# A change to a kernel

A Trainium2 kernel in Tile. Each change is traced through the code before it is run; then its result is given, and at the end why.

## The inputs

From the reference program:

~~~python
kernel_name = 'mk_conv_preact_d2_conv_nchw128_7b6f99'
~~~

The reference program's inputs, by name, type and shape:

~~~text
x: float32 [16, 128, 64, 64]
L0_conv_w_is: float32 [512, 128]
L0_conv_b_is: float32 [512]
L0_conv_w_ss: float32 [512, 128, 2]
L0_conv_b_ss: float32 [512]
L1_conv_pre_w: float32 [4, 128]
L1_conv_pre_b: float32 [4]
L1_conv_q_weights: float32 [2, 4, 3]
L1_conv_post_w: float32 [128, 4]
L1_conv_post_b: float32 [128]
~~~

## The kernel

This version passes the check below.

~~~python
import math
from contextlib import ExitStack
import numpy as np
import concourse.bass as bass
import concourse.tile as tile
from concourse import mybir
from concourse.masks import make_identity
from concourse._compat import with_exitstack
F32 = mybir.dt.float32
AF = mybir.ActivationFunctionType
ALU = mybir.AluOpType
PSUM = bass.MemoryType.PSUM
P = 128
NB = 16
NH = 64
NW = 64
SLOTS = 32
PAIRS = SLOTS // 2
NC = PAIRS * NB
RING = 40
ROWS = 4
BLOCK = ROWS * NW
CHUNK = 2 * BLOCK
EARLY = 24
LEAST = 128
AHEAD = RING - SLOTS
BAND = NW + 1
NSTEP = BAND + NW + SLOTS - 1
EPS = 1e-5
ROUND = 12582912.0
TWO_PI = float(np.nextafter(np.float32(2.0 * math.pi), np.float32(0.0)))
GO, GF, GI, GG = 0, 1, 2, 3
FUNC = {GO: AF.Sigmoid, GF: AF.Sigmoid, GI: AF.Sigmoid, GG: AF.Tanh}
ORDER = (GF, GI, GG, GO)
def constants():
    group = np.kron(np.eye(32), np.full((4, 4), 0.25))
    signs = [(1, 1 - 2 * (s >> 2 & 1), 1 - 2 * (s >> 1 & 1), 1 - 2 * (s & 1)) for s in range(8)]
    bits = np.array([[i >> (3 - w) & 1 for w in range(4)] for i in range(16)])
    expand = np.zeros((16, 16))
    angle = np.zeros((4, 16))
    shift = np.zeros((16, 1))
    for s, sg in enumerate(signs):
        for j in range(16):
            n = int(np.dot(sg, bits[j])) % 4
            expand[2 * s, j] = (1, 0, -1, 0)[n] / 8
            expand[2 * s + 1, j] = (0, 1, 0, -1)[n] / 8
        angle[:, 2 * s] = angle[:, 2 * s + 1] = np.array(sg) / 4
        shift[2 * s] = 0.25
    mask = np.kron(np.eye(8), np.ones((16, 1)))
    src = np.arange(16)
    for w in range(4):
        c, t = 8 >> w, 8 >> ((w + 2) % 4)
        src = np.array([src[i ^ t] if i & c else src[i] for i in range(16)])
    sign = np.zeros((4, 16))
    for i in range(16):
        sign[:, src[i]] = 1 - 2 * bits[i]
    wide = np.concatenate([group, np.tile(expand, (8, 1)), mask, np.tile(shift, (8, 1))], axis=1)
    four = np.concatenate([angle, np.tile(angle, (1, 8)), np.tile(sign, (1, 8))], axis=1)
    return wide.astype(np.float32), four.astype(np.float32)
@with_exitstack
def kernel_body(
    ctx: ExitStack,
    tc: tile.TileContext,
    x: bass.AP,
    w_is: bass.AP,
    b_is: bass.AP,
    w_ss: bass.AP,
    b_ss: bass.AP,
    pre_w: bass.AP,
    pre_b: bass.AP,
    q_weights: bass.AP,
    post_w: bass.AP,
    post_b: bass.AP,
    wide: bass.AP,
    four: bass.AP,
    out: bass.AP,
):
    nc = tc.nc
    xv = x.rearrange("b c h w -> b c (h w)")
    ov = out.rearrange("b c h w -> b c (h w)")
    const = ctx.enter_context(tc.tile_pool(name="const", bufs=1))
    dram = ctx.enter_context(tc.tile_pool(name="dram", bufs=1, space=bass.MemoryType.DRAM))
    ring = const.tile([P, RING // ROWS, NB, BLOCK], F32, name="ring")
    NLOW = NH - RING
    low = dram.tile([NB, P, NLOW * NW], F32, name="low")
    wide_sb = const.tile([P, 153], F32, name="wide_sb")
    group = wide_sb[:, 0:128]
    expand = wide_sb[:, 128:144]
    mask = wide_sb[:, 144:152]
    shift = wide_sb[:, 152:153]
    mean1 = const.tile([P, NB], F32, name="mean1")
    rstd1 = const.tile([P, NB], F32, name="rstd1")
    mean2 = const.tile([P, NB], F32, name="mean2")
    rstd2 = const.tile([P, NB], F32, name="rstd2")
    NG2 = NH // 4
    stats = const.tile([P, NB, NG2, 6], F32, name="stats")
    w_theta = const.tile([P, 128], F32, name="w_theta")
    w_image = const.tile([P, NB, 48], F32, name="w_image")
    b_image = const.tile([P, NB], F32, name="b_image")
    b_theta = const.tile([P, 1], F32, name="b_theta")
    w_amp = const.tile([P, 2, 128], F32, name="w_amp")
    w_out = const.tile([P, 128], F32, name="w_out")
    b_out = const.tile([P, 1], F32, name="b_out")
    def block(r):
        return (r + AHEAD if r < SLOTS else r - SLOTS) // ROWS
    def channel_stats(mv, b, n):
        nc.vector.bn_aggr(mv[:, b, :], stats[:, b, 0:n].rearrange("p g s -> p (g s)"))
    def finish_stats(pool, psum, mv, mean, rstd, which):
        ps = psum.tile([P, NB], F32, name=f"gm{which}", tag="small")
        nc.tensor.matmul(ps, lhsT=group, rhs=mv[:, :, 0], start=True, stop=True)
        nc.vector.tensor_copy(mean, ps)
        var = pool.tile([P, NB], F32, name=f"var{which}", tag="gn_var")
        nc.vector.tensor_sub(var, mv[:, :, 0], mean)
        nc.vector.tensor_mul(var, var, var)
        nc.vector.tensor_add(var, var, mv[:, :, 1])
        ps = psum.tile([P, NB], F32, name=f"gv{which}", tag="small")
        nc.tensor.matmul(ps, lhsT=group, rhs=var, start=True, stop=True)
        nc.vector.tensor_scalar_add(var, ps, EPS)
        sd = pool.tile([P, NB], F32, name=f"sd{which}", tag="gn_sd")
        nc.scalar.activation(sd, var, AF.Sqrt)
        r0 = pool.tile([P, NB], F32, name=f"r0{which}", tag="gn_r0")
        nc.vector.reciprocal(r0, sd)
        nc.vector.tensor_mul(sd, r0, r0)
        nc.vector.tensor_mul(sd, sd, var)
        nc.vector.tensor_scalar(sd, sd, -0.5, 1.5, ALU.mult, ALU.add)
        nc.vector.tensor_mul(rstd, r0, sd)
    with ExitStack() as scan:
        wpool = scan.enter_context(tc.tile_pool(name="wpool", bufs=1))
        wxT = wpool.tile([P, 512], F32, name="wxT")
        w0T = wpool.tile([P, 512], F32, name="w0T")
        w1T = wpool.tile([P, 512], F32, name="w1T")
        wsT = wpool.tile([P, 512], F32, name="wsT")
        bias = wpool.tile([P, 4], F32, name="bias")
        hinv = wpool.tile([P, NH], F32, name="hinv")
        cinv = wpool.tile([P, NH], F32, name="cinv")
        small = scan.enter_context(tc.tile_pool(name="small", bufs=2))
        gates = scan.enter_context(tc.tile_pool(name="gates", bufs=1))
        ps_small = scan.enter_context(tc.tile_pool(name="ps_small", bufs=1, space=PSUM))
        def inv_step(j):
            ps = ps_small.tile([P, 4], F32, name=f"inv_ps{j}", tag="small")
            for g in range(4):
                nc.tensor.matmul(
                    ps[:, g : g + 1],
                    lhsT=wsT[:, g * 128 : (g + 1) * 128],
                    rhs=hinv[:, j : j + 1],
                    start=True,
                    stop=True,
                )
            yield
            ac = small.tile([P, 4], F32, name=f"inv_a{j}", tag="inv_a")
            for g in ORDER:
                nc.scalar.activation(
                    ac[:, g : g + 1], ps[:, g : g + 1], FUNC[g], bias=bias[:, g : g + 1]
                )
            yield
            ig = small.tile([P, 2], F32, name=f"inv_i{j}", tag="inv_i")
            nc.gpsimd.tensor_mul(ig[:, 0:1], ac[:, GF : GF + 1], cinv[:, j : j + 1])
            nc.gpsimd.tensor_mul(ig[:, 1:2], ac[:, GI : GI + 1], ac[:, GG : GG + 1])
            nc.gpsimd.tensor_add(cinv[:, j + 1 : j + 2], ig[:, 0:1], ig[:, 1:2])
            th = small.tile([P, 1], F32, name=f"inv_t{j}", tag="inv_t")
            nc.scalar.activation(th, cinv[:, j + 1 : j + 2], AF.Tanh)
            yield
            nc.gpsimd.tensor_mul(hinv[:, j + 1 : j + 2], th, ac[:, GO : GO + 1])
        with ExitStack() as prep:
            pp = prep.enter_context(tc.tile_pool(name="prep", bufs=1))
            rest_pool = prep.enter_context(tc.tile_pool(name="rest", bufs=6))
            ps_prep = prep.enter_context(tc.tile_pool(name="ps_prep", bufs=2, space=PSUM))
            wx_n = pp.tile([P, 4, P], F32, name="wx_n")
            ws_n = pp.tile([P, 4, 2 * P], F32, name="ws_n")
            nc.scalar.dma_start(out=wx_n, in_=w_is.rearrange("(g o) c -> o g c", o=P))
            nc.scalar.dma_start(out=ws_n, in_=w_ss.rearrange("(g o) c k -> o g (c k)", o=P))
            b0 = pp.tile([P, 4], F32, name="b0")
            b1 = pp.tile([P, 4], F32, name="b1")
            nc.scalar.dma_start(out=b0, in_=b_is.rearrange("(g o) -> o g", o=P))
            nc.scalar.dma_start(out=b1, in_=b_ss.rearrange("(g o) -> o g", o=P))
            nc.scalar.dma_start(out=wide_sb, in_=wide)
            four_sb = pp.tile([4, 272], F32, name="four_sb")
            nc.scalar.dma_start(out=four_sb, in_=four)
            qw = pp.tile([P, 24], F32, name="qw")
            nc.scalar.dma_start(
                out=qw, in_=q_weights.rearrange("l w a -> (l w a)").partition_broadcast(P)
            )
            prew = pp.tile([4, P], F32, name="prew")
            preb = pp.tile([4, 1], F32, name="preb")
            postT = pp.tile([4, P], F32, name="postT")
            nc.scalar.dma_start(out=prew, in_=pre_w)
            nc.scalar.dma_start(out=preb, in_=pre_b.rearrange("(w one) -> w one", one=1))
            nc.scalar.dma_start(out=postT, in_=post_w.rearrange("o w -> w o"))
            nc.scalar.dma_start(out=b_out, in_=post_b.rearrange("(o one) -> o one", one=1))
            ident = pp.tile([P, P], F32, name="ident")
            make_identity(nc, ident)
            for g in range(4):
                for n, (dst, src) in enumerate(
                    ((wxT, wx_n[:, g, :]), (w0T, ws_n[:, g, 0::2]), (w1T, ws_n[:, g, 1::2]))
                ):
                    tp = ps_prep.tile([P, P], F32, name=f"tp{g}_{n}", tag="tp")
                    nc.tensor.transpose(tp, src, ident)
                    nc.scalar.copy(dst[:, g * 128 : (g + 1) * 128], tp)
            nc.vector.tensor_add(wsT, w0T, w1T)
            nc.vector.tensor_add(bias, b0, b1)
            nc.vector.memset(hinv[:, 0:1], 0.0)
            nc.vector.memset(cinv[:, 0:1], 0.0)
            q3 = qw.rearrange("p (n a) -> p a n", a=3)
            ang = pp.tile([P, 2, 3, 8], F32, name="ang")
            nc.vector.tensor_add(ang[:, 1, 0, :], q3[:, 0, :], q3[:, 2, :])
            nc.vector.tensor_sub(ang[:, 1, 1, :], q3[:, 0, :], q3[:, 2, :])
            nc.vector.tensor_copy(ang[:, 1, 2, :], q3[:, 1, :])
            nc.vector.tensor_scalar(
                ang[:, 0], ang[:, 1], 1.0 / (4.0 * math.pi), 0.25, ALU.mult, ALU.add
            )
            nc.vector.tensor_scalar_mul(ang[:, 1], ang[:, 1], 1.0 / (4.0 * math.pi))
            rnd = pp.tile([P, 2, 3, 8], F32, name="rnd")
            nc.vector.tensor_scalar(rnd, ang, ROUND, ROUND, ALU.add, ALU.subtract)
            nc.vector.tensor_sub(ang, ang, rnd)
            trig = pp.tile([P, 2, 3, 8], F32, name="trig")
            nc.scalar.activation(trig, ang, AF.Sin, scale=TWO_PI)
            co = gates.tile([P, 8, 8], F32, name="co")
            nc.vector.tensor_mul(co[:, 0], trig[:, 0, 0, :], trig[:, 0, 2, :])
            nc.vector.tensor_mul(co[:, 1], trig[:, 1, 0, :], trig[:, 0, 2, :])
            nc.vector.tensor_mul(co[:, 2], trig[:, 0, 1, :], trig[:, 1, 2, :])
            nc.vector.tensor_mul(co[:, 3], trig[:, 1, 1, :], trig[:, 1, 2, :])
            nc.vector.tensor_scalar_mul(co[:, 4:8], co[:, 0:4], -1.0)
            tp = ps_prep.tile([P, 16], F32, name="wt_ps", tag="tp")
            nc.tensor.matmul(tp, lhsT=prew, rhs=four_sb[:, 0:16], start=True, stop=True)
            nc.gpsimd.memset(w_image, 0.0)
            for j in range(8):
                nc.scalar.copy(w_theta[:, 16 * j : 16 * j + 16], tp)
            tp = ps_prep.tile([P, 1], F32, name="bt_ps", tag="tp")
            nc.tensor.matmul(tp, lhsT=four_sb[:, 16:144], rhs=preb, start=True, stop=True)
            nc.vector.tensor_add(b_theta, tp, shift)
            tp = ps_prep.tile([P, P], F32, name="wo_ps", tag="tp")
            nc.tensor.matmul(tp, lhsT=four_sb[:, 144:272], rhs=postT, start=True, stop=True)
            nc.scalar.copy(w_out, tp)
            cur = gates.tile([P, 2, 16], F32, name="amp_in")
            nc.vector.tensor_copy(cur[:, 0], expand)
            nc.vector.memset(cur[:, 1], 0.0)
            def rotate(s, l, w):
                d = gates.tile([P, 2, 16], F32, name=f"amp{l}{w}", tag=f"amp{w % 2}")
                n = 4 * l + w
                A, B, D, E, _nA, nB, nD, nE = (co[:, i, n : n + 1] for i in range(8))
                sv = s.rearrange("p c (h q l) -> p c h q l", q=2, l=8 >> w)
                dv = d.rearrange("p c (h q l) -> p c h q l", q=2, l=8 >> w)
                sm = s.rearrange("p c (h q l) -> p (c h) q l", q=2, l=8 >> w)
                dm = d.rearrange("p c (h q l) -> p (c h) q l", q=2, l=8 >> w)
                nc.vector.tensor_scalar_mul(d, s, A)
                def add(to, by, of):
                    nc.vector.scalar_tensor_tensor(to, of, by, to, ALU.mult, ALU.add)
                add(dm[:, :, 0], nD, sm[:, :, 1])
                add(dm[:, :, 1], D, sm[:, :, 0])
                for q in range(2):
                    add(dv[:, 0, :, q], (B, nB)[q], sv[:, 1, :, q])
                    add(dv[:, 1, :, q], (nB, B)[q], sv[:, 0, :, q])
                    add(dv[:, 0, :, q], E, sv[:, 1, :, 1 - q])
                    add(dv[:, 1, :, q], nE, sv[:, 0, :, 1 - q])
                return d
            def cnot(s, c, t):
                d = gates.tile([P, 2, 16], F32, name=f"cnot{c}", tag=f"amp{c % 2}")
                for ri in range(2):
                    sv = s[:, ri].rearrange("p (a b c d) -> p a b c d", a=2, b=2, c=2)
                    dv = d[:, ri].rearrange("p (a b c d) -> p a b c d", a=2, b=2, c=2)
                    def at(v, cv, tv):
                        k = [slice(None)] * 5
                        k[1 + c] = cv
                        if tv is not None:
                            k[1 + t] = tv
                        return v[tuple(k)]
                    nc.vector.tensor_copy(at(dv, 0, None), at(sv, 0, None))
                    nc.vector.tensor_copy(at(dv, 1, 0), at(sv, 1, 1))
                    nc.vector.tensor_copy(at(dv, 1, 1), at(sv, 1, 0))
                return d
            def circuit(cur):
                for w in range(4):
                    cur = rotate(cur, 0, w)
                    yield
                for w in range(4):
                    cur = cnot(cur, w, (w + 1) % 4)
                    yield
                for w in range(4):
                    cur = rotate(cur, 1, w)
                    yield
                flat = cur.rearrange("p c a -> p (c a)")
                for g in range(8):
                    nc.vector.tensor_scalar_mul(
                        w_amp[:, g // 4, 32 * (g % 4) : 32 * (g % 4) + 32], flat, mask[:, g : g + 1]
                    )
                yield
            steps = circuit(cur)
            mv1 = pp.tile([P, NB, 2], F32, name="mv1")
            done = 0
            for b in range(NB):
                n = SLOTS * NW
                for k0, k1, at in ((AHEAD // ROWS, RING // ROWS, 0), (0, AHEAD // ROWS, n)):
                    nc.sync.dma_start(
                        out=ring[:, k0:k1, b, :],
                        in_=xv[b, :, at : at + (k1 - k0) * BLOCK].rearrange("c (k n) -> c k n", n=BLOCK),
                    )
                of = [ring[:, k : k + 2, b, :] for k in range(0, RING // ROWS, 2)]
                for k in range(RING * NW, NH * NW, CHUNK):
                    rest = rest_pool.tile([P, CHUNK], F32, name=f"rest{b}_{k}", tag="rest")
                    nc.sync.dma_start(out=rest, in_=xv[b, :, k : k + CHUNK])
                    of.append(rest)
                for k, v in enumerate(of):
                    nc.vector.bn_stats(stats[:, b, k, :], v)
                channel_stats(mv1, b, len(of))
                while done * NB < EARLY * (b + 1):
                    for _ in inv_step(done):
                        pass
                    done += 1
            finish_stats(pp, ps_small, mv1, mean1, rstd1, 1)
        work = scan.enter_context(tc.tile_pool(name="work", bufs=1))
        ps_gate = scan.enter_context(tc.tile_pool(name="ps_gate", bufs=7, space=PSUM))
        hst = [work.tile([P, 2, NC], F32, name=f"hst{i}") for i in range(2)]
        cst = work.tile([P, 2, NC], F32, name="cst")
        xns = [work.tile([P, 2, NC], F32, name=f"xn{i}") for i in range(2)]
        dst = [work.tile([P, 2, NC], F32, name=f"diff{i}") for i in range(2)]
        edge = work.tile([P, NW, NB], F32, name="edge")
        none = work.tile([P, NB], F32, name="none")
        nc.gpsimd.memset(none, 0.0)
        for v in (*hst, cst, *xns, *dst):
            nc.gpsimd.memset(v, 0.0)
        origin = ring[:, 0, 0, 0:1]
        def active(t):
            return max(0, t - BAND - NW + 1), min(t + 1, SLOTS)
        def columns(t):
            lo, hi = active(t)
            return lo // 2 * NB, (hi + 1) // 2 * NB
        def wide(t):
            a, b = columns(t)
            a, b = max(0, min(a, b - LEAST)), max(b, min(NC, a + LEAST))
            return a, b
        def diagonal(t, band, q, j0, j1):
            j = j0
            while j < j1:
                odd = (j + AHEAD // 2 * (1 - band)) % 2
                n = 1 if odd or j + 1 == j1 else (j1 - j) // 2 * 2
                r = 2 * j + q + AHEAD * (1 - band)
                at = r // ROWS * NB * BLOCK + r % ROWS * NW + t - BAND * band - 2 * j - q
                dims = [[BLOCK, NB]]
                if n > 1:
                    dims = [[NB * BLOCK - ROWS, n // 2], [2 * NW - 2, 2]] + dims
                yield j, n, bass.AP(origin.tensor, origin.offset + at, [list(origin.ap[0])] + dims)
                j += n
        def slots(t, band):
            return max(0, t - BAND * band - NW + 1), min(SLOTS, t - BAND * band + 1)
        def over(v, n):
            if n == 1:
                return v
            return v.unsqueeze(1).unsqueeze(1).to_broadcast([P, n // 2, 2, NB])
        def by_pairs(v, q, j, n):
            v = v[:, q, j * NB : (j + n) * NB]
            return v if n == 1 else v.rearrange("p (k h i) -> p k h i", h=2, i=NB)
        def normalised(t):
            xn = xns[t % 2]
            for band in range(2):
                s0, s1 = slots(t, band)
                j0, j1 = max(0, s0 - 1 + s0 % 2) // 2, (s1 + 1) // 2
                for j, n, x0 in diagonal(t, band, 0, j0, j1):
                    nc.gpsimd.tensor_sub(by_pairs(xn, 0, j, n), x0, over(mean1, n))
                j0, j1 = s0 // 2, s1 // 2
                uppers = diagonal(t, band, 0, j0, j1)
                for (j, n, lower), (_, _, upper) in zip(diagonal(t, band, 1, j0, j1), uppers):
                    nc.gpsimd.tensor_sub(by_pairs(xn, 1, j, n), lower, upper)
            a, b = columns(t)
            v = xn[:, :, a:b].rearrange("p q (j i) -> p q j i", i=NB)
            n = (b - a) // NB
            r = rstd1.unsqueeze(1).unsqueeze(1).to_broadcast([P, 2, n, NB])
            nc.gpsimd.tensor_mul(v, v, r)
        def gate_ps(t):
            a, b = wide(t)
            ps = {}
            for g in ORDER:
                ps[g] = ps_gate.tile([P, 2, NC], F32, name=f"ps{t}_{g}", tag="gate")
                nc.tensor.matmul(
                    ps[g][:, :, a:b],
                    lhsT=wxT[:, g * 128 : (g + 1) * 128],
                    rhs=xns[t % 2][:, :, a:b],
                    start=True,
                    stop=True,
                )
            return ps
        def one_slot(v, s):
            j = s // 2 * NB
            return v[:, s % 2, j : j + NB]
        def begin(copy, v, s, of, r):
            copy(one_slot(v, s), of[:, r : r + 1].to_broadcast([P, NB]))
        def differences(t, now, diff):
            a, b = columns(t)
            nc.vector.tensor_sub(diff[:, 1, a:b], now[:, 1, a:b], now[:, 0, a:b])
            if a == 0:
                above = edge[:, t - BAND, :] if BAND <= t < BAND + NW else none
                nc.gpsimd.tensor_sub(diff[:, 0, 0:NB], above, now[:, 0, 0:NB])
            a1 = max(a, NB)
            if a1 < b:
                nc.gpsimd.tensor_sub(diff[:, 0, a1:b], now[:, 1, a1 - NB : b - NB], now[:, 0, a1:b])
        def residual(t, new):
            for band in range(2):
                s0, s1 = slots(t, band)
                for q in range(2):
                    j0, j1 = (s0 + 1 - q) // 2, (s1 + 1 - q) // 2
                    for j, n, x1 in diagonal(t, band, q, j0, j1):
                        nc.gpsimd.tensor_add(x1, x1, by_pairs(new, q, j, n))
            for g in range(NG2):
                if t == 4 * g + 3 + (NW - 1 if 4 * g < SLOTS else BAND + NW - 1 - SLOTS):
                    waiting.extend((g, i) for i in range(NB))
                    if 4 * g < NLOW:
                        nc.sync.dma_start(
                            out=low[:, :, 4 * g * NW : (4 * g + 4) * NW].rearrange("b c n -> c b n"),
                            in_=ring[:, block(4 * g)],
                        )
        def statistics(n):
            for _ in range(min(len(waiting), n)):
                g, i = waiting.pop(0)
                q = block(4 * g)
                nc.vector.bn_stats(stats[:, i, g, :], ring[:, q, i, :])
                if i == NB - 1 and 4 * g < NLOW:
                    nc.sync.dma_start(
                        out=ring[:, q],
                        in_=xv[:, :, (RING + 4 * g) * NW : (RING + 4 * g + 4) * NW].rearrange(
                            "b c n -> c b n"
                        ),
                    )
        def step(t, ps):
            a, b = columns(t)
            a0, b0 = wide(t)
            now, new, diff = hst[t % 2], hst[(t + 1) % 2], dst[t % 2]
            inv = inv_step(EARLY + t) if t < NH - 1 - EARLY else iter(())
            def product(g, half, w, rhs):
                nc.tensor.matmul(
                    ps[g][:, half, a0:b0],
                    lhsT=w[:, g * 128 : (g + 1) * 128],
                    rhs=rhs[:, a0:b0],
                    start=False,
                    stop=True,
                    skip_group_check=True,
                )
            def add(g):
                v = ps[g][:, 1, a:b]
                nc.vector.tensor_add(v, v, both[g][:, a:b])
            def activate(g):
                to = act[GG] if g == GG else ps[g]
                nc.scalar.activation(
                    to[:, :, a:b], ps[g][:, :, a:b], FUNC[g], bias=bias[:, g : g + 1]
                )
            differences(t, now, diff)
            for g in ORDER:
                product(g, 0, wsT, now[:, 0])
            next(inv, None)
            if t > SLOTS:
                next(steps, None)
            statistics(6)
            if t:
                residual(t - 1, now)
            if t + 2 < NSTEP:
                normalised(t + 2)
            both = {}
            for g in ORDER:
                both[g] = work.tile([P, NC], F32, name=f"both{t}_{g}", tag=f"both{g}")
                nc.scalar.copy(both[g][:, a:b], ps[g][:, 0, a:b])
            act = {g: ps[g] for g in ORDER}
            act[GG] = work.tile([P, 2, NC], F32, name=f"g{t}", tag="g")
            for g in (GF, GI):
                product(g, 1, w1T, diff[:, 1])
            for g in (GF, GI):
                product(g, 0, w0T, diff[:, 0])
            for g in (GG, GO):
                product(g, 1, w1T, diff[:, 1])
                product(g, 0, w0T, diff[:, 0])
            add(GF)
            activate(GF)
            add(GI)
            activate(GI)
            next(inv, None)
            add(GG)
            activate(GG)
            c = cst[:, :, a:b]
            nc.vector.tensor_mul(c, c, act[GF][:, :, a:b])
            add(GO)
            activate(GO)
            next(inv, None)
            later = gate_ps(t + 1) if t + 1 < NSTEP else None
            ig = act[GI][:, :, a:b]
            nc.vector.tensor_mul(ig, ig, act[GG][:, :, a:b])
            th = act[GG]
            for q in range(2):
                nc.vector.tensor_add(c[:, q], c[:, q], ig[:, q])
                nc.scalar.activation(th[:, q, a:b], c[:, q], AF.Tanh)
            fresh = [
                (s, SLOTS * band + s)
                for band in range(2)
                for s in [t + 1 - BAND * band]
                if 0 <= s < SLOTS
            ]
            for q in range(2):
                nc.vector.tensor_mul(new[:, q, a:b], th[:, q, a:b], act[GO][:, q, a:b])
                for s, r in fresh:
                    if s % 2 == q:
                        begin(nc.vector.tensor_copy, new, s, hinv, r)
                        begin(nc.scalar.copy, cst, s, cinv, r)
            next(inv, None)
            if SLOTS - 1 <= t < SLOTS - 1 + NW:
                nc.gpsimd.tensor_copy(edge[:, t - SLOTS + 1, :], one_slot(new, SLOTS - 1))
            return later
        waiting = []
        begin(nc.gpsimd.tensor_copy, hst[0], 0, hinv, 0)
        begin(nc.gpsimd.tensor_copy, cst, 0, cinv, 0)
        with tc.manual_schedule():
            normalised(0)
            normalised(1)
            ps = gate_ps(0)
            for t in range(NSTEP):
                ps = step(t, ps)
            residual(NSTEP - 1, hst[NSTEP % 2])
        for g, i in waiting:
            nc.vector.bn_stats(stats[:, i, g, :], ring[:, block(4 * g), i, :])
        mv2 = small.tile([P, NB, 2], F32, name="mv2")
        for b in range(NB):
            channel_stats(mv2, b, NG2)
        finish_stats(small, ps_small, mv2, mean2, rstd2, 2)
        nc.vector.tensor_mul(
            w_image[:, :, 16:32],
            w_theta[:, 0:16].unsqueeze(1).to_broadcast([P, NB, 16]),
            rstd2.unsqueeze(2).to_broadcast([P, NB, 16]),
        )
        mr = small.tile([P, NB], F32, name="mr", tag="gn_var")
        nc.vector.tensor_mul(mr, mean2, rstd2)
        ps = ps_small.tile([P, NB], F32, name="mr_ps", tag="small")
        nc.tensor.matmul(ps, lhsT=w_theta, rhs=mr, start=True, stop=True)
        nc.vector.tensor_sub(b_image, b_theta.to_broadcast([P, NB]), ps)
    lowp = ctx.enter_context(tc.tile_pool(name="lowp", bufs=3))
    trp = ctx.enter_context(tc.tile_pool(name="trp", bufs=2))
    ps_t = ctx.enter_context(tc.tile_pool(name="ps_t", bufs=2, space=PSUM))
    ps_a = ctx.enter_context(tc.tile_pool(name="ps_a", bufs=1, space=PSUM))
    ps_o = ctx.enter_context(tc.tile_pool(name="ps_o", bufs=1, space=PSUM))
    def image(b):
        lt = lowp.tile([P, NLOW * NW], F32, name=f"low{b}", tag="low")
        nc.gpsimd.dma_start(out=lt, in_=low[b])
        at = [lt[:, 512 * k : 512 * k + 512] for k in range(NLOW // 8)]
        for k in range(NLOW // 8, 8):
            q = block(8 * k)
            at.append(ring[:, q : q + 2, b, :])
        return lt, at
    def angles(b, at):
        th = ps_t.tile([P, 512], F32, name=f"theta{b}", tag="theta")
        for h in range(2):
            for j in (2, 3, 1, 0):
                nc.tensor.matmul(
                    th[32 * j : 32 * j + 32, :],
                    lhsT=w_image[:, b, 16 - 16 * h : 48 - 16 * h],
                    rhs=at[2 * j + h],
                    start=(h == 0),
                    stop=(h == 1),
                    tile_position=(0, 32 * j),
                )
        y = trp.tile([P, 512], F32, name=f"y{b}", tag="y")
        nc.scalar.activation(y, th, AF.Identity, bias=b_image[:, b : b + 1])
        r = trp.tile([P, 512], F32, name=f"r{b}", tag="r")
        nc.vector.tensor_scalar(r, y, ROUND, ROUND, ALU.add, ALU.subtract)
        nc.vector.tensor_sub(y, y, r)
        nc.scalar.activation(y, y, AF.Sin, scale=TWO_PI)
        return y
    def squares(b, tr):
        sq = []
        for h in range(2):
            am = ps_a.tile([P, 512], F32, name=f"am{b}_{h}", tag=f"am{h}")
            nc.tensor.matmul(am, lhsT=w_amp[:, h, :], rhs=tr, start=True, stop=True)
            s = trp.tile([P, 512], F32, name=f"sq{b}_{h}", tag=f"sq{h}")
            nc.scalar.activation(s, am, AF.Square)
            sq.append(s)
        return sq
    def finish(b, lt, at, sq):
        for h in range(2):
            po = [ps_o.tile([P, 512], F32, name=f"po{b}_{h}_{j}", tag=f"po{j}") for j in range(4)]
            for j in range(4):
                k = 32 * j
                nc.tensor.matmul(
                    po[j],
                    lhsT=w_out[k : k + 32, :],
                    rhs=sq[h][k : k + 32, :],
                    start=True,
                    stop=True,
                    tile_position=(k, 0),
                )
            for j in range(4):
                x1 = at[4 * h + j]
                y = po[j]
                if len(x1.shape) == 3:
                    y = y.rearrange("p (k n) -> p k n", n=BLOCK)
                nc.vector.scalar_tensor_tensor(x1, y, b_out, x1, ALU.add, ALU.add)
        nc.sync.dma_start(out=ov[b, :, 0 : NLOW * NW], in_=lt)
        for r0, r1 in ((NLOW, SLOTS), (SLOTS, NH)):
            q = block(r0)
            nc.sync.dma_start(
                out=ov[b, :, r0 * NW : r1 * NW].rearrange("c (k n) -> c k n", n=BLOCK),
                in_=ring[:, q : q + (r1 - r0) // ROWS, b, :],
            )
    before = None
    for b in range(NB):
        lt, at = image(b)
        tr = angles(b, at)
        if before is not None:
            finish(*before)
        before = (b, lt, at, squares(b, tr))
    finish(*before)
_INS = [
    "x",
    "L0_conv_w_is",
    "L0_conv_b_is",
    "L0_conv_w_ss",
    "L0_conv_b_ss",
    "L1_conv_pre_w",
    "L1_conv_pre_b",
    "L1_conv_q_weights",
    "L1_conv_post_w",
    "L1_conv_post_b",
]
def kernel(**inputs):
    import concourse.bacc as _bacc
    from concourse.bass_utils import run_bass_kernel_spmd as _run
    nc = _bacc.Bacc("TRN2", target_bir_lowering=False, num_devices=1)
    arrays, args = {}, []
    wide, four = constants()
    given = [(name, np.ascontiguousarray(inputs[name])) for name in _INS]
    for name, a in given + [("wide", wide), ("four", four)]:
        arrays[f"in_{name}_dram"] = a
        args.append(
            nc.dram_tensor(
                f"in_{name}_dram", a.shape, mybir.dt.from_np(a.dtype), kind="ExternalInput"
            ).ap()
        )
    args.append(nc.dram_tensor("out_0_dram", (NB, P, NH, NW), F32, kind="ExternalOutput").ap())
    with tile.TileContext(nc) as tc:
        kernel_body(tc, *args)
    r = _run(nc, [arrays], core_ids=[0])
    return r.results[0]["out_0_dram"]
~~~

## The check

Each version is built for the chip and then run in the instruction-level simulator with its race detector on. The run must end, and the outputs must be finite and agree with the reference within bounds. A version can fail by a data race, a semaphore race, a deadlock, NaN or inf, wrong values, a read of memory that it has not written, or a refusal by the build. The simulator fills memory that was never written with NaN and refuses most reads of bytes that still belong to an earlier tile. Tile gives a tile its slot at its first write; tiles of one tag take their slots in the order in which the code first writes them, while other ready work may be reordered; a deadlock over slots is found when the kernel is built. The race detector takes semaphore waits and drains, with what follows from them, as order. Queue order serves between TensorE's matmuls and transposes, except in the row-tile case below; on another engine it does not order a compute instruction's write after an earlier compute instruction's read, whatever the distance. It also counts as data races, when nothing orders them, two engines on one PSUM bank and 32-partition quadrant, reads included; two matmuls from different row tiles of one tiling mode into one bank and quadrant; and two Pool instructions in which different Q7 cores both read or both write the same 16 partitions, the cores being counted from each operand's start partition. A wait on an engine's compute instruction covers its earlier compute instructions. Most reads of SBUF or PSUM bytes last written under another tensor's name are refused, padding included.

## Change 1, to the kernel above

~~~diff
--- before.py
+++ after.py
@@ -124,6 +124,7 @@
         nc.vector.tensor_mul(sd, sd, var)
         nc.vector.tensor_scalar(sd, sd, -0.5, 1.5, ALU.mult, ALU.add)
         nc.vector.tensor_mul(rstd, r0, sd)
+    small = ctx.enter_context(tc.tile_pool(name="small", bufs=2))
     with ExitStack() as scan:
         wpool = scan.enter_context(tc.tile_pool(name="wpool", bufs=1))
         wxT = wpool.tile([P, 512], F32, name="wxT")
@@ -133,7 +134,12 @@
         bias = wpool.tile([P, 4], F32, name="bias")
         hinv = wpool.tile([P, NH], F32, name="hinv")
         cinv = wpool.tile([P, NH], F32, name="cinv")
-        small = scan.enter_context(tc.tile_pool(name="small", bufs=2))
+        state = scan.enter_context(tc.tile_pool(name="state", bufs=1))
+        hst = [state.tile([P, 2, NC], F32, name=f"hst{i}") for i in range(2)]
+        xns = [state.tile([P, 2, NC], F32, name=f"xn{i}") for i in range(2)]
+        none = state.tile([P, NB], F32, name="none")
+        for v in (*hst, *xns, none):
+            nc.gpsimd.memset(v, 0.0)
         gates = scan.enter_context(tc.tile_pool(name="gates", bufs=1))
         ps_small = scan.enter_context(tc.tile_pool(name="ps_small", bufs=1, space=PSUM))
         def inv_step(j):
@@ -163,7 +169,7 @@
             nc.gpsimd.tensor_mul(hinv[:, j + 1 : j + 2], th, ac[:, GO : GO + 1])
         with ExitStack() as prep:
             pp = prep.enter_context(tc.tile_pool(name="prep", bufs=1))
-            rest_pool = prep.enter_context(tc.tile_pool(name="rest", bufs=6))
+            rest_pool = prep.enter_context(tc.tile_pool(name="rest", bufs=4))
             ps_prep = prep.enter_context(tc.tile_pool(name="ps_prep", bufs=2, space=PSUM))
             wx_n = pp.tile([P, 4, P], F32, name="wx_n")
             ws_n = pp.tile([P, 4, 2 * P], F32, name="ws_n")
@@ -243,15 +249,18 @@
                 sm = s.rearrange("p c (h q l) -> p (c h) q l", q=2, l=8 >> w)
                 dm = d.rearrange("p c (h q l) -> p (c h) q l", q=2, l=8 >> w)
                 nc.vector.tensor_scalar_mul(d, s, A)
-                def add(to, by, of):
+                yield
+                terms = [(dm[:, :, 0], nD, sm[:, :, 1]), (dm[:, :, 1], D, sm[:, :, 0])]
+                for q in range(2):
+                    terms += [
+                        (dv[:, 0, :, q], (B, nB)[q], sv[:, 1, :, q]),
+                        (dv[:, 1, :, q], (nB, B)[q], sv[:, 0, :, q]),
+                        (dv[:, 0, :, q], E, sv[:, 1, :, 1 - q]),
+                        (dv[:, 1, :, q], nE, sv[:, 0, :, 1 - q]),
+                    ]
+                for to, by, of in terms:
                     nc.vector.scalar_tensor_tensor(to, of, by, to, ALU.mult, ALU.add)
-                add(dm[:, :, 0], nD, sm[:, :, 1])
-                add(dm[:, :, 1], D, sm[:, :, 0])
-                for q in range(2):
-                    add(dv[:, 0, :, q], (B, nB)[q], sv[:, 1, :, q])
-                    add(dv[:, 1, :, q], (nB, B)[q], sv[:, 0, :, q])
-                    add(dv[:, 0, :, q], E, sv[:, 1, :, 1 - q])
-                    add(dv[:, 1, :, q], nE, sv[:, 0, :, 1 - q])
+                    yield
                 return d
             def cnot(s, c, t):
                 d = gates.tile([P, 2, 16], F32, name=f"cnot{c}", tag=f"amp{c % 2}")
@@ -264,26 +273,23 @@
                         if tv is not None:
                             k[1 + t] = tv
                         return v[tuple(k)]
-                    nc.vector.tensor_copy(at(dv, 0, None), at(sv, 0, None))
-                    nc.vector.tensor_copy(at(dv, 1, 0), at(sv, 1, 1))
-                    nc.vector.tensor_copy(at(dv, 1, 1), at(sv, 1, 0))
+                    for to, of in (((0, None), (0, None)), ((1, 0), (1, 1)), ((1, 1), (1, 0))):
+                        nc.vector.tensor_copy(at(dv, *to), at(sv, *of))
+                        yield
                 return d
             def circuit(cur):
                 for w in range(4):
-                    cur = rotate(cur, 0, w)
-                    yield
+                    cur = yield from rotate(cur, 0, w)
                 for w in range(4):
-                    cur = cnot(cur, w, (w + 1) % 4)
-                    yield
+                    cur = yield from cnot(cur, w, (w + 1) % 4)
                 for w in range(4):
-                    cur = rotate(cur, 1, w)
-                    yield
+                    cur = yield from rotate(cur, 1, w)
                 flat = cur.rearrange("p c a -> p (c a)")
                 for g in range(8):
                     nc.vector.tensor_scalar_mul(
                         w_amp[:, g // 4, 32 * (g % 4) : 32 * (g % 4) + 32], flat, mask[:, g : g + 1]
                     )
-                yield
+                    yield
             steps = circuit(cur)
             mv1 = pp.tile([P, NB, 2], F32, name="mv1")
             done = 0
@@ -302,32 +308,27 @@
                 for k, v in enumerate(of):
                     nc.vector.bn_stats(stats[:, b, k, :], v)
                 channel_stats(mv1, b, len(of))
-                while done * NB < EARLY * (b + 1):
+                while b < NB - 1 and done * (NB - 1) < EARLY * (b + 1):
                     for _ in inv_step(done):
                         pass
                     done += 1
             finish_stats(pp, ps_small, mv1, mean1, rstd1, 1)
         work = scan.enter_context(tc.tile_pool(name="work", bufs=1))
         ps_gate = scan.enter_context(tc.tile_pool(name="ps_gate", bufs=7, space=PSUM))
-        hst = [work.tile([P, 2, NC], F32, name=f"hst{i}") for i in range(2)]
         cst = work.tile([P, 2, NC], F32, name="cst")
-        xns = [work.tile([P, 2, NC], F32, name=f"xn{i}") for i in range(2)]
         dst = [work.tile([P, 2, NC], F32, name=f"diff{i}") for i in range(2)]
         edge = work.tile([P, NW, NB], F32, name="edge")
-        none = work.tile([P, NB], F32, name="none")
-        nc.gpsimd.memset(none, 0.0)
-        for v in (*hst, cst, *xns, *dst):
-            nc.gpsimd.memset(v, 0.0)
+        for v in dst:
+            nc.vector.memset(v[:, :, 0:LEAST], 0.0)
         origin = ring[:, 0, 0, 0:1]
         def active(t):
             return max(0, t - BAND - NW + 1), min(t + 1, SLOTS)
         def columns(t):
             lo, hi = active(t)
             return lo // 2 * NB, (hi + 1) // 2 * NB
-        def wide(t):
+        def wide(t, least=LEAST):
             a, b = columns(t)
-            a, b = max(0, min(a, b - LEAST)), max(b, min(NC, a + LEAST))
-            return a, b
+            return max(0, min(a, b - least)), max(b, min(NC, a + least))
         def diagonal(t, band, q, j0, j1):
             j = j0
             while j < j1:
@@ -366,7 +367,7 @@
             r = rstd1.unsqueeze(1).unsqueeze(1).to_broadcast([P, 2, n, NB])
             nc.gpsimd.tensor_mul(v, v, r)
         def gate_ps(t):
-            a, b = wide(t)
+            a, b = wide(t, LEAST // 2)
             ps = {}
             for g in ORDER:
                 ps[g] = ps_gate.tile([P, 2, NC], F32, name=f"ps{t}_{g}", tag="gate")
@@ -446,7 +447,8 @@
                 product(g, 0, wsT, now[:, 0])
             next(inv, None)
             if t > SLOTS:
-                next(steps, None)
+                for _ in range(3):
+                    next(steps, None)
             statistics(6)
             if t:
                 residual(t - 1, now)
@@ -456,6 +458,7 @@
             for g in ORDER:
                 both[g] = work.tile([P, NC], F32, name=f"both{t}_{g}", tag=f"both{g}")
                 nc.scalar.copy(both[g][:, a:b], ps[g][:, 0, a:b])
+            next(inv, None)
             act = {g: ps[g] for g in ORDER}
             act[GG] = work.tile([P, 2, NC], F32, name=f"g{t}", tag="g")
             for g in (GF, GI):
@@ -469,7 +472,6 @@
             activate(GF)
             add(GI)
             activate(GI)
-            next(inv, None)
             add(GG)
             activate(GG)
             c = cst[:, :, a:b]
@@ -526,81 +528,94 @@
         ps = ps_small.tile([P, NB], F32, name="mr_ps", tag="small")
         nc.tensor.matmul(ps, lhsT=w_theta, rhs=mr, start=True, stop=True)
         nc.vector.tensor_sub(b_image, b_theta.to_broadcast([P, NB]), ps)
-    lowp = ctx.enter_context(tc.tile_pool(name="lowp", bufs=3))
+    lowp = ctx.enter_context(tc.tile_pool(name="lowp", bufs=11))
     trp = ctx.enter_context(tc.tile_pool(name="trp", bufs=2))
     ps_t = ctx.enter_context(tc.tile_pool(name="ps_t", bufs=2, space=PSUM))
     ps_a = ctx.enter_context(tc.tile_pool(name="ps_a", bufs=1, space=PSUM))
     ps_o = ctx.enter_context(tc.tile_pool(name="ps_o", bufs=1, space=PSUM))
-    def image(b):
-        lt = lowp.tile([P, NLOW * NW], F32, name=f"low{b}", tag="low")
-        nc.gpsimd.dma_start(out=lt, in_=low[b])
-        at = [lt[:, 512 * k : 512 * k + 512] for k in range(NLOW // 8)]
-        for k in range(NLOW // 8, 8):
-            q = block(8 * k)
-            at.append(ring[:, q : q + 2, b, :])
-        return lt, at
-    def angles(b, at):
-        th = ps_t.tile([P, 512], F32, name=f"theta{b}", tag="theta")
+    NT = NLOW * NW // CHUNK
+    x1s, turns, sqs = {}, {}, {}
+    def load(b):
+        x1s[b] = []
+        for k in range(NT):
+            lt = lowp.tile([P, CHUNK], F32, name=f"low{b}_{k}", tag="low")
+            nc.gpsimd.dma_start(out=lt, in_=low[b, :, k * CHUNK : (k + 1) * CHUNK])
+            x1s[b].append(lt)
+        for r in range(NLOW, NH, 2 * ROWS):
+            q = block(r)
+            x1s[b].append(ring[:, q : q + 2, b, :])
+    def angles(b):
+        th = ps_t.tile([P, CHUNK], F32, name=f"theta{b}", tag="theta")
         for h in range(2):
             for j in (2, 3, 1, 0):
                 nc.tensor.matmul(
                     th[32 * j : 32 * j + 32, :],
                     lhsT=w_image[:, b, 16 - 16 * h : 48 - 16 * h],
-                    rhs=at[2 * j + h],
+                    rhs=x1s[b][2 * j + h],
                     start=(h == 0),
                     stop=(h == 1),
                     tile_position=(0, 32 * j),
                 )
-        y = trp.tile([P, 512], F32, name=f"y{b}", tag="y")
+        y = trp.tile([P, CHUNK], F32, name=f"y{b}", tag="y")
         nc.scalar.activation(y, th, AF.Identity, bias=b_image[:, b : b + 1])
-        r = trp.tile([P, 512], F32, name=f"r{b}", tag="r")
-        nc.vector.tensor_scalar(r, y, ROUND, ROUND, ALU.add, ALU.subtract)
-        nc.vector.tensor_sub(y, y, r)
+        nc.vector.tensor_scalar(th, y, ROUND, ROUND, ALU.add, ALU.subtract)
+        nc.vector.tensor_sub(y, y, th)
         nc.scalar.activation(y, y, AF.Sin, scale=TWO_PI)
-        return y
-    def squares(b, tr):
-        sq = []
+        turns[b] = y
+    def squares(b):
+        sqs[b] = []
         for h in range(2):
-            am = ps_a.tile([P, 512], F32, name=f"am{b}_{h}", tag=f"am{h}")
-            nc.tensor.matmul(am, lhsT=w_amp[:, h, :], rhs=tr, start=True, stop=True)
-            s = trp.tile([P, 512], F32, name=f"sq{b}_{h}", tag=f"sq{h}")
+            am = ps_a.tile([P, CHUNK], F32, name=f"am{b}_{h}", tag=f"am{h}")
+            nc.tensor.matmul(am, lhsT=w_amp[:, h, :], rhs=turns[b], start=True, stop=True)
+            s = trp.tile([P, CHUNK], F32, name=f"sq{b}_{h}", tag=f"sq{h}")
             nc.scalar.activation(s, am, AF.Square)
-            sq.append(s)
-        return sq
-    def finish(b, lt, at, sq):
-        for h in range(2):
-            po = [ps_o.tile([P, 512], F32, name=f"po{b}_{h}_{j}", tag=f"po{j}") for j in range(4)]
-            for j in range(4):
-                k = 32 * j
-                nc.tensor.matmul(
-                    po[j],
-                    lhsT=w_out[k : k + 32, :],
-                    rhs=sq[h][k : k + 32, :],
-                    start=True,
-                    stop=True,
-                    tile_position=(k, 0),
-                )
-            for j in range(4):
-                x1 = at[4 * h + j]
-                y = po[j]
-                if len(x1.shape) == 3:
-                    y = y.rearrange("p (k n) -> p k n", n=BLOCK)
-                nc.vector.scalar_tensor_tensor(x1, y, b_out, x1, ALU.add, ALU.add)
-        nc.sync.dma_start(out=ov[b, :, 0 : NLOW * NW], in_=lt)
-        for r0, r1 in ((NLOW, SLOTS), (SLOTS, NH)):
+            sqs[b].append(s)
+    def outputs(b, h):
+        po = [ps_o.tile([P, CHUNK], F32, name=f"po{b}_{h}_{j}", tag=f"po{j}") for j in range(4)]
+        for j in range(4):
+            k = 32 * j
+            nc.tensor.matmul(
+                po[j],
+                lhsT=w_out[k : k + 32, :],
+                rhs=sqs[b][h][k : k + 32, :],
+                start=True,
+                stop=True,
+                tile_position=(k, 0),
+            )
+        return po
+    def finish(b, h, po):
+        for j in range(4):
+            k = 4 * h + j
+            x1 = x1s[b][k]
+            y = po[j]
+            if k >= NT:
+                y = y.rearrange("p (k n) -> p k n", n=BLOCK)
+            nc.vector.scalar_tensor_tensor(x1, y, b_out, x1, ALU.add, ALU.add)
+            if k < NT:
+                nc.sync.dma_start(out=ov[b, :, k * CHUNK : (k + 1) * CHUNK], in_=x1)
+        for r0, r1 in (((NLOW, SLOTS),), ((SLOTS, NH),))[h]:
             q = block(r0)
             nc.sync.dma_start(
                 out=ov[b, :, r0 * NW : r1 * NW].rearrange("c (k n) -> c k n", n=BLOCK),
                 in_=ring[:, q : q + (r1 - r0) // ROWS, b, :],
             )
-    before = None
-    for b in range(NB):
-        lt, at = image(b)
-        tr = angles(b, at)
-        if before is not None:
-            finish(*before)
-        before = (b, lt, at, squares(b, tr))
-    finish(*before)
+    with tc.manual_schedule():
+        for b in range(3):
+            load(b)
+        angles(0)
+        angles(1)
+        squares(0)
+        for b in range(NB):
+            if b + 3 < NB:
+                load(b + 3)
+            po = outputs(b, 0)
+            finish(b, 0, po)
+            if b + 2 < NB:
+                angles(b + 2)
+            po = outputs(b, 1)
+            if b + 1 < NB:
+                squares(b + 1)
+            finish(b, 1, po)
 _INS = [
     "x",
     "L0_conv_w_is",
~~~

### Trace

1. Hunks in order.
- a. `small` moves from `scan` to `ctx`.
- b. New pool `state` with `hst`, `xns`, `none`, zeroed on GpSimd before prep.
- c. `rest` bufs 6 to 4.
- d. `rotate`, `cnot`, `circuit` yield after each instruction; tags `amp0`, `amp1`.
- e. The early `inv_step` loop gets a new condition.
- f. The `cst` memset is removed; `dst` is zeroed only in `[:, :, 0:LEAST]`, on VectorE.
- g. `wide` takes `least`; `gate_ps` uses `LEAST // 2` = 64; PSUM tag `gate`.
- h. `next(steps)` three times a step; one `next(inv)` moves earlier.
- i. Tail: `lowp` becomes 11 tiles of `[P, 512]`; tag `r` is dropped and PSUM `th` takes the rounding; the order is rewritten under `manual_schedule`.

2. SBUF per partition, against about 208 KiB usable (the Trainium skill, "SBUF — State Buffer").
- `const`: ring 10·16·256·4 = 163840; stats 16·16·6·4 = 6144; `w_image` 3072; `w_amp` 1024; `w_theta` and `w_out` 1024; `wide_sb` 612; the rest under 400. About 176100 bytes, leaving roughly 36900.
- Prep: `state` adds 4·2048 + 64 = 8256, `rest` drops 4096, so growth is 4160. `wpool` 8720; `pp` about 9500 (`wx_n` 2048, `ws_n` 4096, `four_sb` 1088, `ident` 512, `prew` and `postT` 1024, small tiles); `rest` 8192; `state` 8256; `gates` about 640; `small` about 900. Sum 36208, total 212308 against 212992, before padding. The exact limit and padding are not printed, so this stays a risk.
- Scan: the same tiles in other pools, no growth.
- Tail before: `lowp` 3·6144 = 18432, `trp` 4·2·2048 = 16384, sum 34816. After: 11·2048 = 22528, 3·2·2048 = 12288, sum 34816, plus `small` at about 900. Total near 211800, which fits narrowly.

3. Hunk d and h: does the circuit finish? Yields are 8 rotations·11 + 4 cnots·6 + 8 = 120. NSTEP = 65 + 64 + 31 = 160; t runs 33..159, 127 steps, 381 calls. All of `w_amp` is written by t = 72. The tags alternate as before, each `d` on the tag other than that of its source.

4. Hunk e. The condition is `b < 15` and `done * 15 < 24 * (b + 1)`. At b = 0 `done` reaches 2; at b = 14 the bound is 360, so `done` ends at 24 = EARLY. Steps 0..23 run, and `step` continues from `EARLY + t`. Four `next(inv)` calls remain in `step`, matching three yields plus the last part.

5. Hunk f, `cst`: who writes the columns read by `nc.vector.tensor_mul(c, c, act[GF][:, :, a:b])` at t = 0? `active(0)` = (0, 1), so `columns(0)` = (0, 16), and `c = cst[:, :, 0:16]` covers both halves. Before the loop, `begin(nc.gpsimd.tensor_copy, cst, 0, cinv, 0)` writes `one_slot(cst, 0)` = `cst[:, 0, 0:16]` only. Slot 1, `cst[:, 1, 0:16]`, is filled by `begin(nc.scalar.copy, cst, s, cinv, r)` with `fresh` s = t + 1 = 1, only at the end of step 0, after the multiply. The removed loop `for v in (*hst, cst, *xns, *dst)` was its only writer before the multiply. So step 0 reads `cst[:, 1, 0:16]` unwritten under that name. The same repeats at every even t up to 30: at t = 2, columns (0, 32) include slot 3.

6. What do those bytes hold? `work` opens after `prep` closes, and by step 2 prep fills SBUF to within about 700 bytes, so the 2048 bytes of `cst` lie at least largely over `pp` or `rest` tiles. Most reads of bytes last written under another name are refused. Were they fresh, the read would be of memory that it has not written; either way the two `begin` calls for s = 1 overwrite both `new` and `cst` in `[:, 1, 0:16]`, so only the read itself would count.

7. Hunk f, `dst`. `product` reads `diff[:, q][:, a0:b0]`. At t = 0 `wide` gives a = max(0, min(0, 16 − 128)) = 0 and b = 128, inside the zeroed range. From t = 14, b ≥ 128 and `differences` writes a:b. At the end, t = 159, columns are (240, 256) and `wide` gives (128, 256), written under the same name in the middle steps. No unwritten read here.

8. Hunk g: `gate_ps(0)` now writes `ps[g][:, :, 0:64]` with `start=True`, while `product` writes `[0:128]` with `start=False`. Each tile is 2·256·4 = 2048 bytes, one bank. The Trainium skill, "PSUM — Partial Sum Buffer", states that the first-matmul flag clears the written-bits of the whole bank on the written quadrants, and that a later matmul overwrites where the bit is clear. Columns 64..127 are therefore overwritten by the first `product` of each half. The columns used, a:b, lie inside the narrower range at t = 0 (0:16 in 0:64), t = 80 (0:256) and t = 159 (240:256 in 192:256). The values stand.

9. Hunk b. `hst`, `xns` and `none` are zeroed whole, so the wide matmul reads of them are covered.

10. Tail, PSUM. Banks: theta 2, am 2, po 4, total 8, unchanged. `nc.vector.tensor_scalar(th, y, ...)` writes fp32 to PSUM, a legal 4-byte write; `tensor_sub(y, y, th)` has one PSUM input. The write follows ScalarE's read of `th` through `y`.

11. Tail, slots. NT = 24·64/512 = 3. Loads 0..2 take 9 of 11 slots. `load(3)` takes two more, and its third tile waits for a tile of image 0, released after the store in `finish(0, 0)`. That load sits on the GpSimd queue; the work that frees it is on TensorE, VectorE and SP and needs no later load. `angles(3)` comes in trip b = 1, after it. `y2` is written after `squares(0)` has read `y0`; `sq` of image 2 reuses the slots of image 0, freed by `outputs(0, h)`. No cycle appears. The ring store of rows 24..31 follows k = 3 in h = 0, and rows 32..63 follow k = 4..7.

12. Ranking. The prep space margin of step 2 would be met first, at the build, but the printed sum stays under the limit. The read in step 5 is certain on every schedule and comes at scan step 0; by step 6 it most likely falls on bytes of an earlier prep tile. The forecast is a refusal of the read of `cst[:, 1, 0:16]`.

Verdict before the run: it reads memory that it has not written, or goes out of bounds (chance of passing: 12 in 100).

### Result

The version read memory that it had not written, or went out of bounds.

~~~text
RuntimeError: Attempt to read data for sbuf tensor cst_926 (id: 171) accessed memory that's potentially conflicting with
  - wx_n_116 (line 174, id: 32)
~~~

## Trying a fix

Step 5 found this fault, and step 6 its neighbour. The refused read of `cst_926` (id 171) is step 0's multiply over `cst[:, 1, 0:16]`; `wx_n_116` (line 174, id 32) is the closed prep tile beneath it. Zeroing `cst` before its `begin` supplies every odd slot.

~~~diff
--- before.py
+++ after.py
@@ -319,4 +319,5 @@
         dst = [work.tile([P, 2, NC], F32, name=f"diff{i}") for i in range(2)]
         edge = work.tile([P, NW, NB], F32, name="edge")
+        nc.gpsimd.memset(cst, 0.0)
         for v in dst:
             nc.vector.memset(v[:, :, 0:LEAST], 0.0)
~~~

The memset writes all 512 columns of `cst` under its own name before `begin` and step 0, so the odd slot t + 1, read at each even step t up to 30 before its `begin`, holds zero. It adds no tile and no space, and its engine is that of the original. The later code has not yet run: the accumulation into columns 64 to 127 beyond the narrower `gate_ps` in the steps after step 0, and the reordered tail. Both recount clean, so a second fault is possible but not expected. Chance of passing: 84 in 100.

The patched version passed the check.

The pass confirms that zeroing `cst` removes the refusal and that nothing later fails in the simulator; it was not run on a chip. The patch cures the fault and gives up one part of the change, the dropped GpSimd memset of `cst`. `cst[:, 1]` alone would do by the code, since `begin` fills even slots before they are read. "is step 0's multiply" is likely, not shown: the message names no instruction.

## Why change 1 failed

The deciding rule is the checker's, and the message applies it: most reads of bytes last written under another tensor's name are refused. Before the change, the zeroing loop `for v in (*hst, cst, *xns, *dst)` wrote the whole of `cst` under its own name, which protected the multiply over both halves.

By the code, only the checker objects (not run on a chip). The stale slot passes through elementwise work alone, and both `begin` calls overwrite it in `new` and `cst` before a matmul, `differences` or `residual` uses it.

The trace in hindsight. Step 5 decided it, and step 6 placed the bytes over an earlier prep tile, which the message confirms.

Step 2 has two wrong figures that partly cancel. "`pp` about 9500" is 9796 unpadded, and "`small` about 900" is 696. With these, and with the `const` tiles at their exact 176044 instead of "About 176100", the prep total is 212344 rather than 212308. The tail total, which used the same figures, is 211556 unpadded rather than "near 211800".

Step 2 rested on a limit and padding that are not printed, and step 6 drew its overlap from that margin. The result settles both: the build found space and the overlap was real. The patched version keeps the partial `dst` zeroing, the 64-column `gate_ps` and the 11-slot `lowp`, so steps 7, 8 and 11 hold in the simulator.

To carry over. When a change drops or narrows a tile's memset, compare the full range of each read with what has been written under that name by then. Ranges rounded up to pairs of slots can include a slot that is filled only later in the step.
